# A change to a kernel

A Trainium2 kernel in raw Bass. Each change is traced through the code before it is run; then its result is given, and at the end why.

## The inputs

The reference program's inputs, by name, type and shape:

~~~text
x: float32 [5120, 64]
adj: float32 [5120, 5120]
L0_gnn_W_u: float32 [64, 64]
L0_gnn_diag_u: float32 [2048]
L0_gnn_par_u: float32 [2]
L0_gnn_W_i: float32 [64, 64]
L0_gnn_diag_i: float32 [3072]
L0_gnn_par_i: float32 [2]
L0_gnn_ln_gamma: float32 [64]
L0_gnn_ln_beta: float32 [64]
L1_gnn_W0: float32 [64, 64]
L1_gnn_b0: float32 [64]
L1_gnn_W1: float32 [64, 64]
L1_gnn_b1: float32 [64]
L1_gnn_W2: float32 [64, 64]
L1_gnn_b2: float32 [64]
L2_gnn_t: float32 [1]
L3_gnn_W: float32 [64, 128]
~~~

## The kernel

This version passes the check below. Lines that stand in the diff are not repeated here, as marked.

~~~python
import concourse.bass as bass
from concourse import mybir
from contextlib import ExitStack
N = 5120
D = 64
P = 128
C = 512
NC = N // C
TC = C // P
NT = N // P
USERS = 2048
# ... lines 12 to 123 stand in the diff
            return ctx.enter_context(nc.sbuf_tensor(name, shape, f32))
        def ps(name, shape):
            return ctx.enter_context(nc.psum_tensor(name, shape, f32))
        def sem(name):
# ... lines 128 to 134 stand in the diff
        v_sb = sb("vectors_sb", [P, 5, D])
        dg_sb = sb("row_scale", [P, NT])
# ... lines 137 to 143 stand in the diff
        h2 = sb("work2", [P, TC, D])
        s4 = sb("row_sum", [P, TC])
        v4 = sb("row_square_sum", [P, TC])
# ... lines 147 to 161 stand in the diff
        dense_done = sem("dense_done")
        e_ready = sem("e_ready")
        acc_copied = sem("acc_copied")
        partial_saved = sem("partial_saved")
        projected = sem("projected")
        x_ready = sem("x_ready")
# ... lines 168 to 208 stand in the diff
                    source = diag_sb[diag_i]
                else:
                    act.wait_ge(slot_loaded[bufs[src]["slot"]], 16 * bufs[src]["loads"])
# ... lines 212 to 223 stand in the diff
        def _(pool):
            nc.gpsimd.memset(minus_half[:], -0.5).then_inc(exponent_ready, 1)
            pool.wait_ge(exponent_ready, 1)
            for k in range(5 * NC):
                pool.wait_ge(var_ready, k + 1)
# ... lines 229 to 255 stand in the diff
                    if st["squared"]:
# ... lines 257 to 282 stand in the diff
                    pe.wait_ge(acc_copied, m + 1)
                    if m >= 2:
                        pe.wait_ge(x_ready, m - 1)
                    for q in range(TC):
                        last = nc.tensor.matmul(nat[m % 2][:, 0, q, :], acc_sb[m % 2][:, q * P:(q + 1) * P],
                                                w_sb[:, PROJECT[ms], :], start=True, stop=True)
                    if ms == SWEEPS - 1:
# ... lines 290 to 296 stand in the diff
        def _(dve):
            chain = [0]
            norms = [0]
            def link(ins):
                chain[0] += 1
                ins.then_inc(dve_step, 1)
                dve.wait_ge(dve_step, chain[0])
            V = nc.vector
            def centre(src):
                link(V.tensor_reduce(s4[:], src, AX.X, ALU.add))
                link(V.scalar_tensor_tensor(h1[:], bcast4(s4[:]), -1.0 / D, src, ALU.mult, ALU.add))
                link(V.tensor_tensor(h2[:], h1[:], h1[:], ALU.mult))
                norms[0] += 1
                link(V.tensor_reduce(s4[:], h2[:], AX.X, ALU.add))
                V.tensor_scalar(v4[:], s4[:], D * EPS, None, ALU.add).then_inc(var_ready, 1)
                dve.wait_ge(rstd_ready, norms[0])
            def normed(dst):
# ... lines 314 to 320 stand in the diff
                dve.wait_ge(projected, n + 1)
                if s == 0:
                    last = V.tensor_copy(dst, src)
                elif s == 1:
                    centre(src)
                    link(normed(h0[:]))
                    link(V.tensor_tensor(h0[:], h0[:], vec4(V_GAMMA), ALU.mult))
                    link(V.tensor_tensor(h0[:], h0[:], vec4(V_BETA), ALU.add))
                    link(V.scalar_tensor_tensor(h0[:], feat[RESIDUAL[s]][:, rows, :], 2.0, h0[:], ALU.mult, ALU.add))
                    centre(h0[:])
                    last = normed(dst)
                elif s in (2, 3):
                    last = V.tensor_tensor(dst, src, vec4(V_B0 + s - 2), ALU.add)
                elif s == 4:
                    link(V.tensor_tensor(h0[:], src, vec4(V_B2), ALU.add))
                    link(V.tensor_tensor(h0[:], h0[:], feat[RESIDUAL[s]][:, rows, :], ALU.add))
                    centre(h0[:])
                    last = normed(dst)
                elif s == 5:
                    x2 = feat[RESIDUAL[s]][:, rows, :]
                    link(V.tensor_tensor(h0[:], src, x2, ALU.mult))
                    link(V.tensor_reduce(s4[:], h0[:], AX.X, ALU.add))
                    link(V.tensor_scalar(h2[:], x2, 0.9, 1.0, ALU.mult, ALU.add))
                    link(V.scalar_tensor_tensor(h0[:], bcast4(s4[:]), -0.01, h2[:], ALU.mult, ALU.add))
                    centre(h0[:])
                    last = normed(dst)
                else:
                    link(V.tensor_tensor(h0[:], src, bcast4(rdeg[:, rows]), ALU.mult))
                    link(V.tensor_tensor(h0[:], h0[:], nat[n % 2][:, 1], ALU.add))
                    link(V.tensor_tensor(h0[:], h0[:], feat[RESIDUAL[s]][:, rows, :], ALU.add))
                    centre(h0[:])
                    last = normed(dst)
                last.then_inc(x_ready, 1)
                dve.wait_ge(x_ready, n + 1)
            dve.wait_ge(inputs_loaded, 16 * N_INPUTS)
            link(V.tensor_tensor(pp_sb[:], par_sb[:, 0:4:2], par_sb[:, 1:4:2], ALU.mult))
            UT = USERS // P
            link(V.tensor_scalar(dg_sb[:, 0:UT], dg_sb[:, 0:UT], pp_sb[:, 0:1], None, ALU.mult))
# ... lines 359 to 403 stand in the diff
    import numpy as np
    import concourse.bacc as bacc
    from concourse.bass_utils import run_bass_kernel_spmd
    a = {k: np.asarray(v) for k, v in inputs.items()}
    A = a["adj"]
    def blocks(m):
        return np.ascontiguousarray(m.reshape(NC, TC, P, NC, C).transpose(3, 0, 2, 1, 4))
    def tiled(v):
        return np.ascontiguousarray(np.moveaxis(v.reshape(NT, P, *v.shape[1:]), 0, 1))
    L3 = a["L3_gnn_W"]
    weights = np.ascontiguousarray(np.stack([
        a["L0_gnn_W_u"], a["L0_gnn_W_i"], a["L1_gnn_W0"].T, a["L1_gnn_W1"].T, a["L1_gnn_W2"].T,
        L3[:, :D].T, L3[:, D:].T, np.eye(D, dtype=np.float32)], axis=1))
    vecs = np.ascontiguousarray(np.broadcast_to(np.stack([
        a["L0_gnn_ln_gamma"], a["L0_gnn_ln_beta"], a["L1_gnn_b0"], a["L1_gnn_b1"], a["L1_gnn_b2"]]), (P, 5, D)))
# ... lines 419 to 425 stand in the diff
    nc = bacc.Bacc("TRN2", target_bir_lowering=False, num_devices=1)
    args = [nc.dram_tensor(f"in_{k}", v.shape, mybir.dt.float32, kind="ExternalInput").ap() for k, v in arrays.items()]
    out = nc.dram_tensor("out", (P, NT, D), mybir.dt.float32, kind="ExternalOutput").ap()
    layers_kernel(nc, out, *args)
    r = run_bass_kernel_spmd(nc, [{f"in_{k}": v for k, v in arrays.items()}], core_ids=[0])
    got = r.results[0]["out"]
    return np.ascontiguousarray(np.moveaxis(got, 0, 1)).reshape(N, D)
~~~

## The check

Each version is built for the chip and then run in the instruction-level simulator with its race detector on. The run must end, and the outputs must be finite and agree with the reference within bounds. A version can fail by a data race, a semaphore race, a deadlock, NaN or inf, wrong values, a read of memory that it has not written, or a refusal by the build. The simulator fills memory that was never written with NaN and refuses most reads of bytes that still belong to an earlier tile.

## Change 1, to the kernel above

~~~diff
--- before.py
+++ after.py
@@ -12,112 +12,169 @@
 EPS = 1e-5
 SLOTS = 8
 BLOCK = TC * C
-THIS, NEXT = 0, 1
+THIS, NEXT, BOTH, TURN = 0, 1, 2, 3
 SWEEPS = 7
-ASC = {0: True, 1: True, 2: False, 3: True, 4: False, 5: True, 6: False}
+ASC = {0: True, 1: True, 2: False, 3: True, 4: False, 5: True, 6: True}
 MATRIX = {0: "A", 1: "A", 2: "W", 3: "W", 4: "W", 5: "A", 6: "A", 7: None}
-LAG = {0: 0, 1: 2, 2: 3, 3: 3, 4: 2, 5: 3, 6: 0}
+LAG = {1: 2, 2: 3, 3: 3, 4: 2, 5: 3, 6: 0}
+LAG_SQUARE = 2
+SETTLED = 4
+EARLY = (6, 7, 8, 9)
+EARLY_LOADS = {(1, 6): 9, (2, 1): 8, (2, 5): 7, (3, 1): 6}
+KEPT_LOADS = {(0, 3): 0, (0, 4): 1, (0, 6): 2, (1, 1): 3, (1, 4): 4, (2, 3): 5, (3, 3): 6, (4, 3): 7, (5, 3): 8, (6, 3): 9}
 W_USER, W_ITEM, W_L1_0, W_L1_1, W_L1_2, W_SELF, W_NEIGH, W_EYE = range(8)
 PROJECT = {0: W_EYE, 1: W_EYE, 2: W_L1_0, 3: W_L1_1, 4: W_L1_2, 5: W_EYE, 6: W_NEIGH}
 V_GAMMA, V_BETA, V_B0, V_B1, V_B2 = range(5)
-OPERAND = {0: 1, 1: 2, 2: 1, 3: 0, 4: 2, 5: 0, 6: 1, 7: 2}
-RESIDUAL = {1: 0, 4: 1, 5: 0, 6: 1}
+OPERAND = {0: 0, 1: 2, 2: 0, 3: 1, 4: 2, 5: 1, 6: 0, 7: 2}
+RESIDUAL = {1: 1, 4: 0, 5: 1, 6: 0}
+X_BUF = 1
+def blocks_of(s):
+    order = list(range(NC)) if ASC[s] else list(range(NC))[::-1]
+    for k, i in enumerate(order):
+        done, ahead = order[:k], order[k + 1:]
+        if s == 0:
+            js = list(range(NC))
+        elif s == 1:
+            js = [i] + ahead[::-1] + done
+        elif s < SWEEPS - 1:
+            js = [i] + done
+        else:
+            js = [i] + ahead
+        yield k, i, js, done if 0 < s < SWEEPS - 1 else []
 def plan():
-    steps, bufs = [], []
-    n = 0
-    for s in range(SWEEPS):
-        order = list(range(NC)) if ASC[s] else list(range(NC))[::-1]
-        blocks = []
-        for k, i in enumerate(order):
-            done, ahead = order[:k], order[k + 1:]
-            if s in (0, 1):
-                js = [i] + ahead[::-1] + done
-            elif s == 1:
-                js = [i] + done
-            else:
-                js = [i] + done
-            if s == 0:
-                js = list(range(NC))
-            for at, j in enumerate(js):
-                blocks.append(dict(sweep=s, I=i, J=j, n=n + k, next=s not in (0, SWEEPS - 1) and j in done,
-                                   first=at == 0, last=at == len(js) - 1,
-                                   first_next=bool(done) and j == done[0],
-                                   last_next=bool(done) and j == done[-1]))
-        n += NC
-        def load(b):
-            if s > 0 and b["I"] == b["J"]:
-                return None
-            bufs.append(dict(kind="load", s=s, I=b["I"], J=b["J"], last=None))
-            return len(bufs) - 1
-        def square(of, b, in_place):
-            if in_place:
-                bufs[of]["squared"] = True
-                return of
-            bufs.append(dict(kind="square", of=of, I=b["I"], last=None))
-            return len(bufs) - 1
-        def step(b, part, buf, squared):
-            steps.append(dict(sweep=s, I=b["I"], J=b["J"], part=part, buf=buf, squared=squared, n=b["n"],
-                              first=b["first_next"] if part else b["first"],
-                              last=b["last_next"] if part else b["last"]))
-            if buf is not None:
-                bufs[buf]["last"] = len(steps) - 1
-                of = bufs[buf].get("of")
-                if of is not None:
-                    bufs[of]["last"] = len(steps) - 1
-        lag = []
-        for at, b in enumerate(blocks):
-            own = load(b)
-            this_w, next_w = MATRIX[s] == "W", MATRIX[s + 1] == "W"
-            if this_w:
-                in_place = own is not None and next_w
-                this = square(own, b, in_place)
-            else:
-                in_place, this = False, own
-            step(b, THIS, this, this_w)
-            if b["next"]:
-                lag.append((at, b, own, next_w))
-            if lag and at - lag[0][0] >= LAG[s]:
-                _, lb, lbuf, lw = lag.pop(0)
-                step(lb, NEXT, lbuf, lw)
-        for _, lb, lbuf, lw in lag:
-            step(lb, NEXT, lbuf, lw)
+    steps, bufs, issue, turns = [], [], [], []
+    def add(s, k, i, j, part, source, buf=None, turn=None, squared=False):
+        steps.append(dict(sweep=s, I=i, J=j, part=part, n=s * NC + k, source=source, buf=buf, turn=turn,
+                          squared=squared))
+        q = len(steps) - 1
+        if buf is not None:
+            bufs[buf]["last"] = q
+            bufs[buf].setdefault("use", q)
+            of = bufs[buf].get("of")
+            if of is not None:
+                bufs[of]["last"] = max(bufs[of].get("last", 0), q)
+    def load(s, i, j):
+        bufs.append(dict(kind="load", s=s, I=i, J=j))
+        issue.append(("slot", len(bufs) - 1))
+        return len(bufs) - 1
+    early = {}
+    for k, i, js, _ in blocks_of(0):
+        turned = [i] + ([0] if i in EARLY else [])
+        natural = [j for j in js if j not in turned]
+        waiting = []
+        for at, j in enumerate(natural):
+            buf = load(0, i, j)
+            if (k, at) in KEPT_LOADS:
+                issue.append(("kept", KEPT_LOADS[k, at]))
+            if (k, at) in EARLY_LOADS:
+                col = EARLY_LOADS[k, at]
+                early[col] = load(1, 0, col)
+            add(0, k, i, j, THIS, "slot", buf)
+            if at in (1, 4) and turned:
+                j = turned.pop(0)
+                turns.append(dict(I=j, J=i, buf=None if j == i else early[i]))
+                turn = len(turns) - 1
+                turns[turn]["step"] = len(steps)
+                add(0, k, i, j, TURN, "kept" if j == i else "slot", turns[turn]["buf"], turn)
+                waiting.append((at + 2, j, turn))
+            if waiting and waiting[0][0] == at:
+                _, j, turn = waiting.pop(0)
+                add(0, k, i, j, THIS, "turned", turn=turn)
+    for s in range(1, SWEEPS):
+        this_w, next_w = MATRIX[s] == "W", MATRIX[s + 1] == "W"
+        lag, at = [], 0
+        def due():
+            while lag and at >= lag[0][0]:
+                lag.pop(0)[1]()
+        for k, i, js, shared in blocks_of(s):
+            for j in js:
+                kept = i == j
+                if s == 1 and i == 0 and j in early:
+                    own = early[j]
+                else:
+                    own = None if kept else load(s, i, j)
+                here = "kept" if kept else "slot"
+                both = j in shared and this_w == next_w and k >= SETTLED
+                next_first = j in shared and this_w and not next_w and k >= SETTLED
+                if both:
+                    add(s, k, i, j, BOTH, here, own, squared=this_w)
+                elif next_first:
+                    add(s, k, i, j, NEXT, here, own)
+                    lag.append((at + LAG_SQUARE, lambda k=k, i=i, j=j, own=own: add(s, k, i, j, THIS, "slot", own, squared=True)))
+                else:
+                    this = own
+                    if this_w and not (own is not None and next_w):
+                        bufs.append(dict(kind="square", of=own, I=i))
+                        this = len(bufs) - 1
+                    if k >= SETTLED and this_w and not next_w:
+                        lag.append((at + LAG_SQUARE, lambda k=k, i=i, j=j, this=this: add(s, k, i, j, THIS, "slot", this, squared=True)))
+                    else:
+                        add(s, k, i, j, THIS, "slot" if this is not None else here, this, squared=this_w)
+                    if j in shared:
+                        lag.append((at + LAG[s], lambda k=k, i=i, j=j, own=own: add(s, k, i, j, NEXT, "slot", own, squared=next_w)))
+                due()
+                at += 1
+        at += NC * NC
+        due()
+    ends = {}
+    for q, st in enumerate(steps):
+        if st["part"] != TURN:
+            for part in ((THIS, NEXT) if st["part"] == BOTH else (st["part"],)):
+                ends.setdefault((st["n"], part), [q, q])[1] = q
+    held = [None] * SLOTS
+    loads = [0] * SLOTS
     for k, b in enumerate(bufs):
-        b["slot"] = k % SLOTS
-        b["loads"] = sum(1 for x in bufs[b["slot"]:k + 1:SLOTS] if x["kind"] == "load")
-    return steps, bufs
-def layers_kernel(nc, out, Anat, At, x, xT, weights, vecs, diag, par, eye):
+        slot = min(range(SLOTS), key=lambda q: -1 if held[q] is None else bufs[held[q]]["last"])
+        b["slot"], b["before"] = slot, held[slot]
+        assert b["before"] is None or bufs[b["before"]]["last"] < b["use"]
+        held[slot] = k
+        loads[slot] += b["kind"] == "load"
+        b["loads"] = loads[slot]
+    return steps, bufs, issue, turns, ends
+def layers_kernel(nc, out, Anat, At, x, weights, vecs, diag, par, eye):
     f32 = mybir.dt.float32
     ALU = mybir.AluOpType
     ACT = mybir.ActivationFunctionType
     AX = mybir.AxisListType
-    steps, bufs = plan()
+    steps, bufs, issue, turns, ends = plan()
     n_chunks = SWEEPS * NC
     squares, square_of = [], {}
     for k, st in enumerate(steps):
-        if st["squared"]:
-            buf = st["buf"]
+        buf = st["buf"]
+        if st["squared"] and buf not in square_of:
+            square_of[buf] = len(squares)
             if bufs[buf]["kind"] == "square":
-                if buf not in square_of:
-                    square_of[buf] = len(squares)
-                    squares.append((bufs[buf]["of"], st["I"], buf, None))
-            elif buf not in square_of:
-                square_of[buf] = len(squares)
+                squares.append((bufs[buf]["of"], st["I"], buf, None))
+            else:
                 before = [q for q in range(k) if steps[q]["buf"] == buf]
                 squares.append((buf, None, buf, before[-1] if before else None))
-    chunk_end = {st["n"]: k for k, st in enumerate(steps) if st["last"] and st["part"] == THIS}
-    next_end = {(st["sweep"], st["I"]): k for k, st in enumerate(steps) if st["last"] and st["part"] == NEXT}
-    def result_of(sweep, i):
-        return sweep * NC + (i if ASC[sweep] else NC - 1 - i)
+    def row_chunk(n):
+        return n % NC if ASC[n // NC] else NC - 1 - n % NC
+    def result_of(s, i):
+        return s * NC + (i if ASC[s] else NC - 1 - i)
     def needs(st):
-        return result_of(st["sweep"] - 1 + st["part"], st["J"]) if st["sweep"] - 1 + st["part"] >= 0 else -1
+        if st["part"] == TURN:
+            return -1
+        s = st["sweep"] - (st["part"] == THIS)
+        return result_of(s, st["J"]) if s >= 0 else -1
     project_after = {}
     for n in range(n_chunks):
-        k = chunk_end[n]
-        nxt = k + 1
-        if nxt < len(steps) and needs(steps[nxt]) != n:
-            k = nxt
+        k = ends[n, THIS][1]
+        if k + 1 < len(steps) and needs(steps[k + 1]) != n:
+            k += 1
         project_after.setdefault(k, []).append(n)
-    next_number = {key: q for q, (key, _) in enumerate(sorted(next_end.items(), key=lambda kv: kv[1]))}
+    this_end = {ends[n, THIS][1]: n for n in range(n_chunks)}
+    next_end = {q[1]: n for (n, part), q in ends.items() if part == NEXT}
+    next_number = {n: m for m, (_, n) in enumerate(sorted(next_end.items()))}
+    both_chunk = {st["n"] for st in steps if st["part"] == BOTH}
+    rowsum_number = {k: q for q, k in enumerate(k for k, st in enumerate(steps) if st["sweep"] == 0 and st["part"] == THIS)}
+    rowsum_of_buf = {steps[k]["buf"]: q for k, q in rowsum_number.items() if steps[k]["source"] == "slot"}
+    turned_use = {steps[k]["turn"]: (k, q) for k, q in rowsum_number.items() if steps[k]["source"] == "turned"}
+    def halves(s):
+        t, x = OPERAND[s], OPERAND[s + 1]
+        low, high = slice(0, D), slice(D, P)
+        assert abs(t - x) == 1
+        return (t, low, high) if t < x else (x, high, low)
     ctx = ExitStack()
     with ctx:
         def sb(name, shape):
@@ -128,7 +185,8 @@
             return ctx.enter_context(nc.semaphore(name))
         slot_sb = [sb(f"slot{q}", [P, TC, C]) for q in range(SLOTS)]
         diag_sb = [sb(f"diagonal{i}", [P, TC, C]) for i in range(NC)]
-        feat = [sb(f"features{q}", [P, NT, D]) for q in range(3)]
+        feats = sb("features", [P, NT, 3, D])
+        feat = [feats[:, :, q, :] for q in range(3)]
         partial = sb("partial", [P, NC, C])
         acc_sb = [sb(f"acc_sb{q}", [P, C]) for q in range(2)]
         w_sb = sb("weights_sb", [P, 8, D])
@@ -137,7 +195,8 @@
         par_sb = sb("par_sb", [P, 4])
         pp_sb = sb("par_product", [P, 2])
         eye_sb = sb("eye_sb", [P, P])
-        rowsum = sb("rowsum", [P, NC, NT])
+        spare = sb("rowsums_then_x3T", [P, C])
+        rowsum = spare[:, 0:NC * NT].rearrange("p (c t) -> p c t", c=NC)
         rdeg = sb("rdeg", [P, NT])
         h0 = sb("work0", [P, TC, D])
         h1 = sb("work1", [P, TC, D])
@@ -147,15 +206,19 @@
         r4 = sb("row_rstd", [P, TC])
         minus_half = sb("minus_half", [P, TC])
         xT_sb = partial[0:D, :, :].rearrange("p c n -> p (c n)")
-        x3T = [feat[0][0:D, q * C // D:(q + 1) * C // D, :].rearrange("p t d -> p (t d)") for q in range(2)]
+        turned_sb = [partial[:, q * TC:(q + 1) * TC, :] for q in range(2)]
+        x3T = spare[0:D, :]
         acc = [ps(f"acc{q}", [P, C]) for q in range(2)]
         acc_next = [ps(f"acc_next{q}", [P, C]) for q in range(2)]
         nat = [ps(f"nat{q}", [P, 2, TC, D]) for q in range(2)]
-        tr = ps("x3_transposed", [D, C])
+        tr = [ps(f"transposed{q}", [P, C]) for q in range(2)]
+        turn_banks = [acc_next[0], acc_next[1], tr[0], tr[1]]
         slot_loaded = [sem(f"slot{q}_loaded") for q in range(SLOTS)]
         diag_loaded = [sem(f"diagonal{i}_loaded") for i in range(NC)]
         inputs_loaded = sem("inputs_loaded")
-        xT_loaded = sem("xT_loaded")
+        x_loaded = sem("x_loaded")
+        x_transposed = sem("x_transposed")
+        xT_copied = sem("xT_copied")
         steps_done = sem("steps_done")
         squares_done = sem("squares_done")
         rowsums_done = sem("rowsums_done")
@@ -168,41 +231,55 @@
         var_ready = sem("var_ready")
         rstd_ready = sem("rstd_ready")
         exponent_ready = sem("exponent_ready")
+        turn_row_done = sem("turn_row_done")
+        turn_row_copied = sem("turn_row_copied")
         x3_transposed = sem("x3_transposed")
         x3T_copied = sem("x3T_copied")
         dve_step = sem("dve_step")
         out_stored = sem("out_stored")
-        N_INPUTS = 8
+        N_INPUTS = 6
         def bcast4(ap):
             return ap.unsqueeze(2).to_broadcast([P, TC, D])
         def vec4(v):
             return v_sb[:, v, :].unsqueeze(1).to_broadcast([P, TC, D])
+        dense_banks = [acc[0][:], acc[1][:], acc_next[0][:], acc_next[1][:], nat[0][:].rearrange("p a t d -> p (a t d)")]
         block = ctx.enter_context(nc.Block())
         @block.sync
         def _(sp):
-            sp.dma_start(xT_sb, xT).then_inc(xT_loaded, 16)
+            sp.dma_start(feat[X_BUF], x).then_inc(x_loaded, 16)
+            sp.dma_start(eye_sb[:], eye).then_inc(inputs_loaded, 16)
             sp.dma_start(w_sb[0:D], weights).then_inc(inputs_loaded, 16)
             sp.dma_start(w_sb[D:P], weights).then_inc(inputs_loaded, 16)
             sp.dma_start(v_sb[:], vecs).then_inc(inputs_loaded, 16)
             sp.dma_start(dg_sb[:], diag).then_inc(inputs_loaded, 16)
             sp.dma_start(par_sb[:], par).then_inc(inputs_loaded, 16)
-            sp.dma_start(eye_sb[:], eye).then_inc(inputs_loaded, 16)
-            sp.dma_start(feat[0][:], x).then_inc(inputs_loaded, 16)
-            sp.dma_start(feat[1][:], x).then_inc(inputs_loaded, 16)
-            for k, b in enumerate(bufs):
-                if b["kind"] != "load":
+            for what, k in issue:
+                if what == "kept":
+                    sp.dma_start(diag_sb[k][:], At[k, k]).then_inc(diag_loaded[k], 16)
                     continue
-                if k >= SLOTS:
-                    sp.wait_ge(steps_done, bufs[k - SLOTS]["last"] + 1)
-                    if bufs[k - SLOTS].get("s") == 0:
-                        sp.wait_ge(rowsums_done, k - SLOTS + 1)
+                b = bufs[k]
+                if b["before"] is not None:
+                    sp.wait_ge(steps_done, bufs[b["before"]]["last"] + 1)
+                    if b["before"] in rowsum_of_buf:
+                        sp.wait_ge(rowsums_done, rowsum_of_buf[b["before"]] + 1)
                 source = Anat if b["s"] == 0 else At
                 sp.dma_start(slot_sb[b["slot"]][:], source[b["I"], b["J"]]).then_inc(slot_loaded[b["slot"]], 16)
-                if k >= SLOTS - 1 and k < SLOTS - 1 + NC:
-                    i = k - SLOTS + 1
-                    sp.dma_start(diag_sb[i][:], At[i, i]).then_inc(diag_loaded[i], 16)
         @block.scalar
         def _(act):
+            for g in range(NT // 8):
+                for h in range(2):
+                    act.wait_ge(x_transposed, 2 * g + h + 1)
+                    nc.scalar.copy(xT_sb[:, (2 * g + h) * C:(2 * g + h + 1) * C], turn_banks[(2 * g + h) % 4][0:D, :]).then_inc(xT_copied, 1)
+            for t in range(len(turns)):
+                if t >= 2:
+                    act.wait_ge(steps_done, turned_use[t - 2][0] + 1)
+                    act.wait_ge(rowsums_done, turned_use[t - 2][1] + 1)
+                for r in range(TC):
+                    if r < TC - 1:
+                        act.wait_ge(turn_row_done, t * (TC - 1) + r + 1)
+                    else:
+                        act.wait_ge(steps_done, turns[t]["step"] + 1)
+                    nc.scalar.copy(turned_sb[t % 2][:, r, :], turn_banks[r][:]).then_inc(turn_row_copied, 1)
             for src, diag_i, dst, before in squares:
                 if src is None:
                     act.wait_ge(diag_loaded[diag_i], 16)
@@ -212,12 +289,11 @@
                     source = slot_sb[bufs[src]["slot"]]
                 if before is not None:
                     act.wait_ge(steps_done, before + 1)
-                if dst != src and dst >= SLOTS:
-                    act.wait_ge(steps_done, bufs[dst - SLOTS]["last"] + 1)
+                if dst != src:
+                    act.wait_ge(steps_done, bufs[bufs[dst]["before"]]["last"] + 1)
                 nc.scalar.activation(slot_sb[bufs[dst]["slot"]][:], source[:], ACT.Square).then_inc(squares_done, 1)
-            for k in range(NC):
-                i = NC - 1 - k
-                act.wait_ge(x_ready, (SWEEPS - 1) * NC + k + 1)
+            for i in range(NC):
+                act.wait_ge(x_ready, (SWEEPS - 1) * NC + i + 1)
                 act.dma_start(out[:, i * TC:(i + 1) * TC, :], feat[OPERAND[SWEEPS]][:, i * TC:(i + 1) * TC, :]).then_inc(out_stored, 16)
             act.wait_ge(out_stored, 16 * NC)
         @block.gpsimd
@@ -229,27 +305,36 @@
                 nc.gpsimd.tensor_tensor(r4[:], v4[:], minus_half[:], ALU.pow).then_inc(rstd_ready, 1)
         @block.tensor
         def _(pe):
-            pe.wait_ge(xT_loaded, 16)
             pe.wait_ge(inputs_loaded, 16 * N_INPUTS)
-            banks = [acc[0], acc[1], acc_next[0], acc_next[1], tr]
+            pe.wait_ge(x_loaded, 16)
+            for c in range(NC):
+                if c >= 4:
+                    pe.wait_ge(xT_copied, c - 3)
+                for q in range(TC):
+                    last = nc.tensor.transpose(turn_banks[c % 4][0:D, q * P:(q + 1) * P], feat[X_BUF][:, c * TC + q, :], eye_sb[:])
+                last.then_inc(x_transposed, 1)
             for g in range(NT // 8):
+                pe.wait_ge(xT_copied, 2 * g + 2)
                 for q in range(8):
                     t = 8 * g + q
                     w = W_USER if t < USERS // P else W_ITEM
-                    bank = banks[g] if g < 4 else nat[0][:].rearrange("p a t d -> p (a t d)")
-                    last = nc.tensor.matmul(bank[:, q * D:(q + 1) * D], xT_sb[:, t * P:(t + 1) * P],
+                    last = nc.tensor.matmul(dense_banks[g][:, q * D:(q + 1) * D], xT_sb[:, t * P:(t + 1) * P],
                                             w_sb[0:D, w, :], start=True, stop=True)
                 last.then_inc(dense_done, 1)
             pe.wait_ge(e_ready, NT // 8)
             known = 0
             for k, st in enumerate(steps):
                 s, n, part = st["sweep"], st["n"], st["part"]
+                first = [p for p in (THIS, NEXT) if ends.get((n, p), (None,))[0] == k]
                 if needs(st) + 1 > known:
                     known = needs(st) + 1
                     pe.wait_ge(x_ready, known)
-                if st["buf"] is None:
-                    pe.wait_ge(diag_loaded[st["I"]], 16)
-                    a = diag_sb[st["I"]]
+                if st["source"] == "kept":
+                    pe.wait_ge(diag_loaded[st["J"]], 16)
+                    a = diag_sb[st["J"]]
+                elif st["source"] == "turned":
+                    pe.wait_ge(turn_row_copied, (st["turn"] + 1) * TC)
+                    a = turned_sb[st["turn"] % 2]
                 else:
                     b = bufs[st["buf"]]
                     a = slot_sb[b["slot"]]
@@ -257,26 +342,42 @@
                         pe.wait_ge(squares_done, square_of[st["buf"]] + 1)
                     else:
                         pe.wait_ge(slot_loaded[b["slot"]], 16 * b["loads"])
-                if part == THIS:
-                    bank = acc[n % 2]
-                    if st["first"] and n >= 2:
-                        pe.wait_ge(acc_copied, n - 1)
-                else:
-                    m = next_number[(s, st["I"])]
-                    bank = acc_next[m % 2]
-                    if st["first"] and m >= 2:
+                if part == TURN:
+                    for r in range(TC):
+                        if st["turn"] > 0:
+                            pe.wait_ge(turn_row_copied, (st["turn"] - 1) * TC + r + 1)
+                        for q in range(TC):
+                            last = nc.tensor.transpose(turn_banks[r][:, q * P:(q + 1) * P], a[:, q, r * P:(r + 1) * P], eye_sb[:])
+                        if r < TC - 1:
+                            last.then_inc(turn_row_done, 1)
+                if THIS in first and n >= 2:
+                    pe.wait_ge(acc_copied, n - 1)
+                if NEXT in first:
+                    m = next_number[n]
+                    if m >= 2:
                         pe.wait_ge(partial_saved, m - 1)
-                x_op = feat[OPERAND[s + part]]
-                for q in range(TC):
-                    half = slice(D * (q % 2), D * (q % 2) + D)
-                    last = nc.tensor.matmul(bank[half, :], x_op[:, st["J"] * TC + q, :], a[:, q, :],
-                                            start=st["first"] and q < 2, stop=st["last"] and q >= 2)
+                if part == BOTH:
+                    low, _, _ = halves(s)
+                    bank = acc_next[next_number[n] % 2]
+                    for q in range(TC):
+                        last = nc.tensor.matmul(bank[:], feats[:, st["J"] * TC + q, low:low + 2, :].rearrange("p b d -> p (b d)"), a[:, q, :],
+                                                start=NEXT in first and q == 0, stop=q == TC - 1 and next_end.get(k) == n)
+                elif part in (THIS, NEXT):
+                    bank = acc[n % 2] if part == THIS else acc_next[next_number[n] % 2]
+                    x_op = feat[OPERAND[s + part]]
+                    ends_here = (this_end if part == THIS else next_end).get(k) == n
+                    if part == THIS and n in both_chunk:
+                        ends_here = True
+                    for q in range(TC):
+                        half = slice(D * (q % 2), D * (q % 2) + D)
+                        last = nc.tensor.matmul(bank[half, :], x_op[:, st["J"] * TC + q, :], a[:, q, :],
+                                                start=part in first and q < 2, stop=ends_here and q >= 2)
                 last.then_inc(steps_done, 1)
-                if s == SWEEPS - 1 and st["first"]:
+                if s == SWEEPS - 1 and THIS in first:
                     if n > (SWEEPS - 1) * NC:
                         pe.wait_ge(x3T_copied, n - (SWEEPS - 1) * NC)
                     for q in range(TC):
-                        last = nc.tensor.transpose(tr[:, q * P:(q + 1) * P], feat[OPERAND[s]][:, st["I"] * TC + q, :], eye_sb[:])
+                        last = nc.tensor.transpose(tr[0][0:D, q * P:(q + 1) * P], feat[OPERAND[s]][:, st["I"] * TC + q, :], eye_sb[:])
                     last.then_inc(x3_transposed, 1)
                 for m in project_after.get(k, []):
                     ms = m // NC
@@ -290,7 +391,7 @@
                         mc = m - (SWEEPS - 1) * NC
                         pe.wait_ge(x3T_copied, mc + 1)
                         for q in range(TC):
-                            last = nc.tensor.matmul(nat[m % 2][:, 1, q, :], x3T[mc % 2][:, q * P:(q + 1) * P],
+                            last = nc.tensor.matmul(nat[m % 2][:, 1, q, :], x3T[:, q * P:(q + 1) * P],
                                                     w_sb[0:D, W_SELF, :], start=True, stop=True)
                     last.then_inc(projected, 1)
         @block.vector
@@ -314,7 +415,7 @@
                 return V.scalar_tensor_tensor(dst, h1[:], float(D) ** 0.5, bcast4(r4[:]), ALU.mult, ALU.mult)
             def finish(n):
                 s = n // NC
-                i = (n % NC) if ASC[s] else NC - 1 - n % NC
+                i = row_chunk(n)
                 rows = slice(i * TC, (i + 1) * TC)
                 src = nat[n % 2][:, 0]
                 dst = feat[OPERAND[s + 1]][:, rows, :]
@@ -359,45 +460,61 @@
             link(V.tensor_scalar(dg_sb[:, UT:NT], dg_sb[:, UT:NT], pp_sb[:, 1:2], None, ALU.mult))
             for g in range(NT // 8):
                 rows = slice(8 * g, 8 * g + 8)
-                bank = [acc[0][:], acc[1][:], acc_next[0][:], acc_next[1][:],
-                        nat[0][:].rearrange("p a t d -> p (a t d)")][g].rearrange("p (t d) -> p t d", d=D)
+                bank = dense_banks[g].rearrange("p (t d) -> p t d", d=D)
                 dve.wait_ge(dense_done, g + 1)
-                e_part = slot_free = rowsum[:, :, :]
                 link(V.tensor_tensor(bank, bank, dg_sb[:, rows].unsqueeze(2).to_broadcast([P, 8, D]), ALU.mult))
-                V.tensor_tensor(feat[1][:, rows, :], bank, feat[0][:, rows, :], ALU.add).then_inc(e_ready, 1)
+                V.tensor_tensor(feat[OPERAND[0]][:, rows, :], bank, feat[X_BUF][:, rows, :], ALU.add).then_inc(e_ready, 1)
             dve.wait_ge(e_ready, NT // 8)
             for k, st in enumerate(steps):
                 s, n = st["sweep"], st["n"]
-                if s == 0:
-                    b = bufs[st["buf"]]
-                    dve.wait_ge(slot_loaded[b["slot"]], 16 * b["loads"])
-                    V.tensor_reduce(rowsum[:, st["I"], st["J"] * TC:(st["J"] + 1) * TC], slot_sb[b["slot"]][:],
-                                    AX.X, ALU.add).then_inc(rowsums_done, 1)
-                if chunk_end.get(n) == k:
+                if k in rowsum_number:
+                    if st["source"] == "turned":
+                        dve.wait_ge(turn_row_copied, (st["turn"] + 1) * TC)
+                        a = turned_sb[st["turn"] % 2]
+                    else:
+                        b = bufs[st["buf"]]
+                        dve.wait_ge(slot_loaded[b["slot"]], 16 * b["loads"])
+                        a = slot_sb[b["slot"]][:]
+                    V.tensor_reduce(rowsum[:, st["I"], st["J"] * TC:(st["J"] + 1) * TC], a, AX.X, ALU.add).then_inc(rowsums_done, 1)
+                if this_end.get(k) == n:
                     dve.wait_ge(steps_done, k + 1)
                     if n >= 2:
                         dve.wait_ge(projected, n - 1)
-                    if (s - 1, st["I"]) in next_number:
-                        dve.wait_ge(partial_saved, next_number[(s - 1, st["I"])] + 1)
-                        V.tensor_tensor(acc_sb[n % 2][:], acc[n % 2][:], partial[:, st["I"], :], ALU.add).then_inc(acc_copied, 1)
-                        dve.wait_ge(acc_copied, n + 1)
+                    copy = acc_sb[n % 2]
+                    earlier = result_of(s - 1, row_chunk(n)) if s > 0 else None
+                    if earlier in next_number:
+                        dve.wait_ge(partial_saved, next_number[earlier] + 1)
+                        ins = V.tensor_tensor(copy[:], acc[n % 2][:], partial[:, row_chunk(n), :], ALU.add)
                     else:
-                        V.tensor_copy(acc_sb[n % 2][:], acc[n % 2][:]).then_inc(acc_copied, 1)
-                if next_end.get((s, st["I"])) == k:
-                    m = next_number[(s, st["I"])]
+                        ins = V.tensor_copy(copy[:], acc[n % 2][:])
+                    if n in both_chunk:
+                        link(ins)
+                        mine = halves(s)[1]
+                        ins = V.tensor_tensor(copy[mine, :], copy[mine, :], acc_next[next_number[n] % 2][mine, :], ALU.add)
+                    ins.then_inc(acc_copied, 1)
+                    dve.wait_ge(acc_copied, n + 1)
+                if next_end.get(k) is not None:
+                    m_of = next_end[k]
+                    m = next_number[m_of]
                     dve.wait_ge(steps_done, k + 1)
-                    V.tensor_copy(partial[:, st["I"], :], acc_next[m % 2][:]).then_inc(partial_saved, 1)
-                if s == SWEEPS - 1 and st["first"]:
+                    i = row_chunk(m_of)
+                    if m_of in both_chunk:
+                        _, mine, others = halves(s)
+                        link(V.memset(partial[mine, i, :], 0.0))
+                        ins = V.tensor_copy(partial[others, i, :], acc_next[m % 2][others, :])
+                    else:
+                        ins = V.tensor_copy(partial[:, i, :], acc_next[m % 2][:])
+                    ins.then_inc(partial_saved, 1)
+                if s == SWEEPS - 1 and ends[n, THIS][0] == k:
                     c = n - (SWEEPS - 1) * NC
                     dve.wait_ge(x3_transposed, c + 1)
-                    if c >= 2:
-                        dve.wait_ge(projected, n - 1)
-                    V.tensor_copy(x3T[c % 2], tr[:]).then_inc(x3T_copied, 1)
+                    dve.wait_ge(projected, n)
+                    V.tensor_copy(x3T, tr[0][0:D, :]).then_inc(x3T_copied, 1)
                 for m in project_after.get(k, []):
                     finish(m)
-                if s == 1 and k == chunk_end[NC] :
+                if k == ends[NC, THIS][1]:
                     dve.wait_ge(rowsums_done, NC * NC)
-                    link(V.tensor_reduce(rdeg[:], rowsum[:].rearrange("p c t -> p t c"), AX.X, ALU.add))
+                    link(V.tensor_reduce(rdeg[:], rowsum.rearrange("p c t -> p t c"), AX.X, ALU.add))
                     link(V.tensor_scalar(rdeg[:], rdeg[:], 1.0, None, ALU.add))
                     link(V.reciprocal(rdeg[:], rdeg[:]))
 def kernel(**inputs):
@@ -419,7 +536,7 @@
     par = np.ascontiguousarray(np.broadcast_to(np.concatenate([a["L0_gnn_par_u"], a["L0_gnn_par_i"]]), (P, 4)))
     arrays = {
         "A_natural": blocks(A), "A_transposed": blocks(A.T),
-        "x": tiled(a["x"]), "xT": np.ascontiguousarray(a["x"].T), "weights": weights, "vecs": vecs,
+        "x": tiled(a["x"]), "weights": weights, "vecs": vecs,
         "diag": tiled(np.concatenate([a["L0_gnn_diag_u"], a["L0_gnn_diag_i"]])), "par": par,
         "eye": np.eye(P, dtype=np.float32),
     }
~~~

### Trace

**Step 1. Hunks in order.**
- Plan: `OPERAND`, `RESIDUAL` and sweep 6's direction change; new parts `BOTH` and `TURN`; `EARLY_LOADS`, `KEPT_LOADS`; slots are chosen by smallest `last` and recorded as `before`.
- Setup: `ends`, `this_end`, `next_end`, `both_chunk`, `halves`.
- Memory: one tensor `feats`; `rowsum` and `x3T` share `spare`; `turned_sb` and `xT_sb` lie in `partial`; `tr` becomes two banks; `turn_banks = [acc_next[0], acc_next[1], tr[0], tr[1]]`.
- Semaphores: `x_loaded`, `x_transposed`, `xT_copied`, `turn_row_done`, `turn_row_copied`; `N_INPUTS` is 6.
- Sync: x loaded once, kept blocks loaded from `issue`, waits on `before`.
- Scalar: PSUM copies for `xT_sb` and for the turned blocks; output order.
- Tensor: x transposes, dense waits on `xT_copied`, `TURN` and `BOTH` branches.
- Vector: row sums from turned blocks, `both_chunk` adds, partial saves, a single `x3T`.
- Host: `xT` dropped.

**Step 2. Space.** SBUF bytes per partition: slots 65536, diagonals 81920, feats 30720, partial 20480, acc_sb 4096, weights 2048, vectors 1280, dg 160, par 16, pp 8, eye 512, spare 2048, rdeg 160, work tiles 3072, four small tiles 64. The sum is 212120. The Trainium skill's SBUF page gives about 208 KiB usable, so about 700 bytes remain, enough to round the small tiles up to 32. PSUM: acc 2, acc_next 2, nat 2, tr 2 make exactly 8 banks. Both fit.

**Step 3. Inputs.** After x, the sync queue issues eye, weights twice, vecs, diag and par: six DMAs on `inputs_loaded`, matching `N_INPUTS = 6`. `x_loaded` is separate and the tensor engine waits 16 on it. The counts agree. The vector engine reads `feat[X_BUF]` only after `dense_done`, which follows that wait.

**Step 4. Transposing x.** The tensor engine runs c = 0..9 and writes `turn_banks[c % 4][0:D, ...]`. The banks are c=0 acc_next[0], c=1 acc_next[1], c=2 tr[0], c=3 tr[1], c=4 acc_next[0], and so on, with c=8 acc_next[0] and c=9 acc_next[1]. Reuse waits `pe.wait_ge(xT_copied, c - 3)`: c=4 waits 1 (copy 0 done), c=8 waits 5 (copy 4 done), c=9 waits 6 (copy 5 done). Within this loop each bank is free before it is overwritten. The scalar side waits `x_transposed, 2g+h+1` and copies chunk 2g+h from the same bank. The reader is correct for every c.

**Step 5. Dense matmuls against those banks.** After all ten transposes comes `pe.wait_ge(xT_copied, 2 * g + 2)`, then matmuls into `dense_banks[g]`. The question is whether that wait also frees the destination.
- g=0: waits 2, writes acc[0]. No transpose used it.
- g=1: waits 4, writes acc[1]. The same.
- g=2: waits 6, writes acc_next[0]. That bank now holds transposed chunk 8, and its reader is the scalar copy with index 8, which makes `xT_copied` 9. A value of 6 shows copies 0 to 5 only.
- g=3: waits 8, writes acc_next[1], which holds chunk 9. Its copy brings the count to 10, and 8 leaves it open.
- g=4: waits 10, writes nat[0]. Too late to protect either bank.

Another edge could still order g=2 behind copy 8. The tensor engine's only other waits before it are `inputs_loaded`, `x_loaded` and `xT_copied` up to 6. The wait on `e_ready` comes after the whole dense loop. On the scalar side, copy 8 waits for `x_transposed` 9, which orders it after the transpose and not before the dense matmul. Nothing orders the two.

The bytes overlap. The copy reads acc_next[0][0:64, 0:512]. The eight matmuls of g=2 write all 128 partitions in columns q*64 to q*64+63, so 0 to 511. The accesses share partitions 0 to 63 of one bank. The Trainium skill's PSUM page says a tensor write and a scalar read in one bank and quadrant at once is a collision, and that the hardware does not arbitrate. Even without overlap in time, chunk 8 of x could be replaced by dense results before it is copied.

The timing favours the bad order: once `xT_copied` reaches 6 the scalar engine still has copies 6, 7 and 8 to do, while the tensor engine has only chunk 9's four transposes and the two short groups g=0 and g=1.

**Step 6. Turned blocks.** `Anat[i,0]` is A[rows 0, columns i] and `At[0,i]` is its transpose, so `turns` with `early[i]` gives the right block, and row r goes to `turned_sb[:, r, :]`. Turn 0 follows `e_ready` 5, so the dense reads of `xT_sb` are over. Turn t waits `turn_row_copied, (t-1)*4 + r + 1` before refilling bank r; for t=1, r=0 that is 1, which is copy 0. The `t-2` wait covers `turned_sb` reuse. These are closed. Kept block 0 is issued after the fourth load, all of which go to empty slots, so the first `TURN` does not block.

**Step 7. Saving partial sums in sweep 4.** This sweep squares and sweep 5 does not, so for k >= 4 `next_first` adds NEXT at once and THIS two blocks later. Chunk k=4 is i=5: its last NEXT comes at block t, its last THIS at t+2. The vector engine walks the steps in order, so it first runs `V.tensor_copy(partial[:, i, :], acc_next[m % 2][:])` for row 5, and then, at this_end, `V.tensor_tensor(copy[:], acc[n % 2][:], partial[:, row_chunk(n), :], ALU.add)`. That row should still hold sweep 3's sum over j = 0..4, and it has been overwritten.

The wait there is for `next_number[earlier] + 1`, the old save, already met. So the read also follows the new write on the vector engine with no completion wait between them. The Trainium skill's VectorE page says program order does not make a same-engine read-after-write safe. This is a second fault, certain in its values, but much later in the run.

**Step 8. Shared `spare`.** `rowsum` is last read in the `rdeg` reduction after chunk 10, and `x3T` is first written in sweep 6. The refill waits `projected, n`, covering the previous chunk's use. No trouble here.

**Step 9. Weighing.** Two faults stand. Sweep 4's overwritten partial sums would give wrong values, if the run got that far. The dense groups g=2 and g=3 write acc_next[0] and acc_next[1] with no order against scalar copies 8 and 9; this is unordered on every schedule and lies in the opening phase, before any adjacency step. The forecast is that the race detector stops the run there, on a PSUM access by the tensor engine against one by the scalar engine.

Verdict before the run: it fails with a data race (chance of passing: 3 in 100).

### Result

The version failed with a data race.

~~~text
PsumBankConflict: PSUM bank conflict (core 0): PE WRITE(acc_next0) and the earlier Activation READ(acc_next0) both use PSUM bank 2, partitions 0-31, and nothing orders them: the earlier instruction is Activation instruction #9 and engine PE is only synchronized with Activation instructions through #6.
Prior Instruction I-968 : ACT TensorCopy wait:S[x_transposed]>=9 out=[dt.float32@partial_set+4096:[[5120, 64], [1, 512]]] in=[dt.float32@acc_next0_set:[[512, 64], [1, 512]]]  update:S[xT_copied]++1
Current Instruction I-1841 :  PE Matmult wait:S[xT_copied]>=6 out=[dt.float32@acc_next0_set:[[512, 128], [1, 64]]] in=[dt.float32@weights_sb_set+64:[[512, 64], [1, 64]], dt.float32@partial_set+2048:[[5120, 64], [1, 128]]] start_tensor_calc=True stop_tensor_calc=True tile_size=(64, 128) tile_position=(0, 0) 
~~~

## Trying a fix

Steps 4 and 5: the Matmult of group g=2 waits `xT_copied` 6, while Activation #9, waiting `x_transposed` 9, still reads acc_next0; g=3 repeats this on acc_next1. All ten copies must finish first. Step 7's sweep-4 save must also follow the read of `partial`.

~~~diff
--- before.py
+++ after.py
@@ -167,4 +167,5 @@
     next_end = {q[1]: n for (n, part), q in ends.items() if part == NEXT}
     next_number = {n: m for m, (_, n) in enumerate(sorted(next_end.items()))}
+    save_at = {max(ends[n, THIS][1], ends[n, NEXT][1]): n for n in next_number}
     both_chunk = {st["n"] for st in steps if st["part"] == BOTH}
     rowsum_number = {k: q for q, k in enumerate(k for k, st in enumerate(steps) if st["sweep"] == 0 and st["part"] == THIS)}
@@ -315,5 +316,5 @@
                 last.then_inc(x_transposed, 1)
             for g in range(NT // 8):
-                pe.wait_ge(xT_copied, 2 * g + 2)
+                pe.wait_ge(xT_copied, NC if g >= 2 else 2 * g + 2)
                 for q in range(8):
                     t = 8 * g + q
@@ -494,6 +495,6 @@
                     ins.then_inc(acc_copied, 1)
                     dve.wait_ge(acc_copied, n + 1)
-                if next_end.get(k) is not None:
-                    m_of = next_end[k]
+                if save_at.get(k) is not None:
+                    m_of = save_at[k]
                     m = next_number[m_of]
                     dve.wait_ge(steps_done, k + 1)
~~~

The ten copies depend only on the finished transposes, so waiting for 10 cannot block. In sweep 4 the save now follows the `acc_copied` wait at the later of the two ends. Saves keep their `next_number` order, and each bank is refilled only two chunks later, so no deadlock should arise. No storage is added. The remaining risk is another fault in the slots, turned blocks or `BOTH` steps, hidden by the early stop. Chance of passing: 77 in 100.

The patched version passed the check.

The run confirms that both orders together let the check finish; the patched version was not run on a chip. This cures both faults. The try's "All ten copies must finish first" holds for g=3; g=2 needs a count of nine, so its wait of 10 is one copy stricter than its destination bank requires. Neither hunk was run alone.

## Why change 1 failed

The deciding rule comes from the Trainium skill's PSUM page and from the check: accesses by two engines to one bank and quadrant must be ordered. The old wait covered the matmul's operand in `xT_sb`, not the last reader of its destination bank. By that page a chip does not arbitrate such a collision, and the missing order could also destroy chunk 8 before it is copied, so a chip can be harmed too.

Before the change xT came by DMA behind `xT_loaded`, so no transposed chunk waited in these banks for a copy.

For the second fault the rule is that a row of `partial` is read before its next sum replaces it. No run showed this fault.

The trace in hindsight. The forecast was right, and step 5 decided it. The recounts of step 2 and the waits of steps 4 and 6 hold. The result settles the doubt over g=2. It does not settle g=3, which was not reached past the first report. Step 7's second fault was not run either, but it follows from the code. The patched version does not have it: `save_at` places each save at the later of the chunk's two ends, after the read.

To carry over. When a matmul reuses a PSUM bank that another engine has read or written, check that some wait orders it behind the last such access to that bank and quadrant, separately from the count that makes the matmul's operand ready.
